# A change to a kernel

A Trainium2 kernel in raw Bass. Each change is traced through the code before it is run; then its result is given, and at the end why.

## The inputs

From the reference program:

~~~python
kernel_name = 'mk_gps_d2_gnn_r8_0b2cc1'
~~~

The reference program's inputs, by name, type and shape:

~~~text
x: float32 [6250, 256]
src: int32 [100000]
dst: int32 [100000]
edge_type_8: int32 [100000]
edge_weight: float32 [100000]
L0_gnn_w_in: float32 [256, 256]
L0_gnn_b_in: float32 [256]
L0_gnn_g_in: float32 [256]
L0_gnn_bt_in: float32 [256]
L0_gnn_w_l: float32 [3, 256, 256]
L0_gnn_a_s: float32 [3, 4, 64]
L0_gnn_a_d: float32 [3, 4, 64]
L0_gnn_b_l: float32 [3, 256]
L0_gnn_g_l: float32 [3, 256]
L0_gnn_bt_l: float32 [3, 256]
L0_mix_Wq: float32 [256, 256]
L0_mix_bq: float32 [256]
L0_mix_Wk: float32 [256, 256]
L0_mix_bk: float32 [256]
L0_mix_Wv: float32 [256, 256]
L0_mix_bv: float32 [256]
L0_mix_Wo: float32 [256, 256]
L0_mix_bo: float32 [256]
L0_mix_W1: float32 [256, 1024]
L0_mix_b1: float32 [1024]
L0_mix_W2: float32 [1024, 256]
L0_mix_b2: float32 [256]
L0_mix_ln1_g: float32 [256]
L0_mix_ln1_b: float32 [256]
L0_mix_ln2_g: float32 [256]
L0_mix_ln2_b: float32 [256]
L0_ffn_Wr: float32 [256, 8]
L0_ffn_br: float32 [8]
L0_ffn_W1: float32 [8, 256, 256]
L0_ffn_b1: float32 [8, 256]
L0_ffn_g1: float32 [8, 256]
L0_ffn_be1: float32 [8, 256]
L0_ffn_m1: float32 [8, 256]
L0_ffn_v1: float32 [8, 256]
L0_ffn_W2: float32 [8, 256, 256]
L0_ffn_b2: float32 [8, 256]
L0_ffn_g2: float32 [8, 256]
L0_ffn_be2: float32 [8, 256]
L0_ffn_m2: float32 [8, 256]
L0_ffn_v2: float32 [8, 256]
L0_ffn_Wo: float32 [8, 256, 256]
L0_ffn_bo: float32 [8, 256]
L1_gnn_weight: float32 [8, 8192]
L1_mix_Wqkv: float32 [768, 256]
L1_mix_ln1_g: float32 [256]
L1_mix_ln1_b: float32 [256]
L1_mix_W1: float32 [256, 256]
L1_mix_b1: float32 [256]
L1_mix_W2: float32 [256, 256]
L1_mix_b2: float32 [256]
L1_mix_ln2_g: float32 [256]
L1_mix_ln2_b: float32 [256]
L1_ffn_W_fx: float32 [256, 512]
L1_ffn_b_fx: float32 [512]
L1_ffn_W_x: float32 [256, 512]
L1_ffn_b_x: float32 [512]
L1_ffn_W_slice: float32 [64, 64]
L1_ffn_b_slice: float32 [64]
L1_ffn_W_q: float32 [64, 64]
L1_ffn_W_k: float32 [64, 64]
L1_ffn_W_v: float32 [64, 64]
L1_ffn_W_out: float32 [512, 256]
L1_ffn_b_out: float32 [256]
L1_ffn_temperature: float32 [1, 8, 1, 1]
~~~

## The kernel

This version passes the check below. Parts that the changes do not touch are left out, as marked.

~~~python
from contextlib import ExitStack
import numpy as np
import concourse.bass as bass
from concourse import mybir
F32 = mybir.dt.float32
F32R = mybir.dt.float32r
I32 = mybir.dt.int32
ALU = mybir.AluOpType
ACT = mybir.ActivationFunctionType
AX = mybir.AxisListType
P = 128
N_NODES = 6250
# ... lines 13 to 19 left out
UNITS = N_TILES // PAIR
UNROLL = 5
ROUNDS = UNITS // UNROLL
# ... lines 23 to 41 left out
class Count:
    def __init__(self, engine, sem):
        self.engine, self.sem, self.base, self.n = engine, sem, 0, 0
    def done(self, instruction):
        instruction.then_inc(self.sem, 1)
        self.n += 1
        self.engine.wait_ge(self.sem, self.base + self.n)
    def enter(self, i, per):
        self.before, self.per = self.base + self.n, per
# ... lines 51 to 84 left out
def build_tables(nc, io, dram, keep, gathers):
    with ExitStack() as stack:
# ... lines 87 to 128 left out
        before = sb("before", [P, N_TILES])
# ... lines 130 to 153 left out
        with nc.Block() as block:
# ... lines 155 to 186 left out
            def _(sp):
# ... lines 188 to 216 left out
                for b in range(BLOCKS):
                    sp.dma_start(dram["first"][b * P * P:(b + 1) * P * P, :].rearrange("(p e) q -> p (e q)", p=P),
# ... lines 219 to 436 left out
        nc.vector.wait_ge(self.s_rstd, n)
        nc.vector.wait_ge(self.s_centred, n)
        for i in range(PAIR):
            last = nc.vector.scalar_tensor_tensor(out[:, i, :], out[:, i, :], self.rstd[:, u, i:i + 1], shift[:, :], ALU.mult, ALU.add)
        return last
def transpose_pair(nc, bank, data, ident):
    for i in range(PAIR):
        for a in range(HALVES):
            last = nc.tensor.transpose(bank[:, a * D + i * P:a * D + i * P + P], data[:, i, a * P:(a + 1) * P], ident[:, :])
    return last
def project_pair(nc, bank, data_t, weight):
    for i in range(PAIR):
        for a in range(HALVES):
            last = nc.tensor.matmul(bank[:, i * D:(i + 1) * D], data_t[:, a, i * P:(i + 1) * P], weight[:, a, :],
                                    start=(a == 0), stop=(a == HALVES - 1))
    return last
def pair_rows(ap):
# ... lines 454 to 465 stand in the diff
    for q in range(2):
        for name in loads:
            part(name, (0, q))
    with sp.Fori(0, ROUNDS - 2) as r:
        for name, ahead in body or [(name, 0) for name in stores] + [(name, 2) for name in loads]:
            part(name, (r, ahead))
    for q in (2, 1):
        for name in stores:
            part(name, (ROUNDS - q, 0))
def slots(r):
    return [(u, r[0] * UNROLL + (r[1] * UNROLL + u + 1)) for u in range(UNROLL)]
def times(r, per):
    return r[0] * per + (r[1] + 1) * per
def pair_at(r, u):
    return bass.ds(r[0] * (UNROLL * PAIR) + (r[1] * UNROLL + u) * PAIR, PAIR)
class Ring:
    def __init__(self, banks, stages, ahead=()):
        self.banks, self.names, self.left, self.ahead = banks, list(stages), list(stages.values()), ahead
    def place(self, name, u):
        s, size = self.names.index(name) * UNROLL + u, len(self.banks)
        before, rounds_back = [q for q in range(s) if q % size == s % size], 0
# ... lines 487 to 489 left out
        shift = (self.names[q // UNROLL] in self.ahead) - (name in self.ahead)
# ... lines 491 to 502 left out
def flow(part, body):
    for k in range(-4, len(PAIR_GROUPS)):
        for name, ahead in body:
            if 0 <= k + ahead < len(PAIR_GROUPS):
                part(name, k + ahead)
# ... lines 508 to 511 left out
class PairRing:
    def __init__(self, banks, body, left):
        self.banks, self.left, self.order = banks, left, []
        flow(lambda name, g: self.order.extend((name, p) for p in pairs_of(g)), [(name, ahead) for name, ahead in body if name in left])
# ... lines 516 to 576 left out
class Projection:
    PE_BODY = [("turn", 0), ("project", 0)]
    def __init__(self, nc, space, io, dram, keep, gathers, layer, scores, banks):
# ... lines 580 to 599 left out
        self.first, self.first_pos = dram["first"], keep["first_pos"]
# ... lines 601 to 704 left out
    def all_sent(self, sp):
        for u in range(UNROLL):
            sp.wait_ge(self.s_sent[u], 16 * ROUNDS)
            sp.wait_ge(self.s_scatter[u][0], self.s_scatter[u][1] + 16 * PAIR * ROUNDS)
    def scatter_pool(self, pool, g):
        pairs = pairs_of(g)
        pool.wait_ge(self.s_sc, pairs[-1] + 1)
        for p in pairs:
            for t in range(p * PAIR, (p + 1) * PAIR):
                self.nc.gpsimd.indirect_dma_start(
                    out=self.first, out_offset=bass.IndirectOffsetOnAxis(ap=self.first_pos[:, t:t + 1], axis=0),
# ... lines 716 to 721 left out
    def part(self, nc, p, y):
        nc.scalar.activation(self.neg[:, p % UNROLL], y, ACT.Relu, scale=-1.0).then_inc(self.s_neg, 1)
# ... lines 724 to 729 left out
def gnn_input(nc, io, dram, keep, gathers, scores):
# ... lines 731 to 734 left out
    with ExitStack() as stack:
# ... lines 736 to 751 left out
        with nc.Block() as block:
            @block.sync
            def _(sp):
                def part(name, g):
                    for p in pairs_of(g):
                        u = p % UNROLL
                        if name == "load":
                            if p >= UNROLL:
                                sp.wait_ge(s_xn, p + 1 - UNROLL)
                            sp.dma_start(x[:, u, :, :], tiles[:, pair_tiles(p), :]).then_inc(s_x[u], 16)
                        elif name == "weights" and p == 0:
                            sp.dma_start(w[:, :, :], io["L0_gnn_w_in"].rearrange("(a p) n -> p a n", p=P)).then_inc(s_w, 16)
                            for n, t in rows.items():
                                sp.dma_start(t[:, :], rows_of(io[f"L0_gnn_{n}"])).then_inc(s_w, 16)
                            project.start_sp(sp)
                        elif name == "store":
                            sp.wait_ge(s_h, p + 1)
                            sp.dma_start(hidden[:, pair_tiles(p), :], h[:, u, :, :]).then_inc(s_sent[u], 16)
                        elif name == "send":
                            project.send(sp, p)
                flow(part, [("load", 3), ("weights", 3), ("store", 0), ("send", 0)])
                for u in range(UNROLL):
                    sp.wait_ge(s_sent[u], 16 * ROUNDS)
# ... lines 775 to 824 left out
                def part(name, g):
                    if name == "root0":
                        ln0.roots(nc, g)
                    elif name == "root1":
                        ln1.roots(nc, g)
                    for p in pairs_of(g):
                        if name == "turn0":
                            act.wait_ge(s_xt, p + 1)
                            nc.scalar.copy(xt[:, p % UNROLL].rearrange("p a n -> p (a n)"), ring.bank(name, p)[:, :]).then_inc(s_xtc, 1)
                        elif name == "turn":
                            project.turn_act(act, p)
                        elif name == "row":
                            project.project_act(act, p)
                        elif name == "elu":
                            act.wait_ge(s_ya, p + 1)
                            elu.part(nc, p, y[:, p % DEEP])
                    if name == "elu":
                        for p in pairs_of(g):
                            elu.exponent(nc, p)
# ... lines 844 to 849 left out
                def part(name, g):
                    if name == "turn" and g == 0:
                        project.start_pe(pe)
                    if name == "project0" and g == 0:
                        pe.wait_ge(s_w, 64)
                    for p in pairs_of(g):
                        u = p % UNROLL
                        if name == "turn0":
                            bank = ring.enter(pe, name, p)
                            pe.wait_ge(s_xn, p + 1)
                            transpose_pair(nc, bank, xn[:, u], keep["ident"]).then_inc(s_xt, 1)
                        elif name == "project0":
                            bank = ring.enter(pe, name, p)
                            pe.wait_ge(s_xtc, p + 1)
                            project_pair(nc, bank, xt[:, u], w).then_inc(s_y, 1)
                        elif name == "turn":
                            pe.wait_ge(s_h, p + 1)
                            project.turn_pe(pe, p, h[:, u])
                        elif name == "project":
                            project.project_pe(pe, p)
                flow(part, Projection.PE_BODY + INPUT_BODY)
def rounds_between(engine, part, first, body, last):
    def run(parts, at, k):
        before = 0
        for name, ahead, groups in parts + [(None, 0, 0)]:
            pairs = [((k[0], k[1], k[2] + q), p) for q in range(before) for p in range(Messages.GROUP // 2)]
            part(name, at(ahead), pairs)
            k, before = (k[0], k[1], k[2] + before), groups
# ... lines 878 to 884 stand in the diff
    def __init__(self, do_pair, turns):
        self.do_pair, self.turns = do_pair, turns
    def begin(self, name, pairs):
        self.pairs, self.done, self.turn, self.total = pairs, 0, 0, UNROLL * self.turns.get(name, 1)
    def slots(self, r):
        for u, n in slots(r):
            yield u, n
            self.turn += 1
            self.catch_up(len(self.pairs) * self.turn // self.total)
    def catch_up(self, n):
        while self.done < min(n, len(self.pairs)):
            self.do_pair(*self.pairs[self.done])
            self.done += 1
    def end(self):
        self.catch_up(len(self.pairs))
def next_group(at):
    return at[0], at[1], at[2] + 1
def groups_in(first, body, last):
    return sum(n for _, n in first) + (ROUNDS - 1) * sum(n for _, _, n in body) + sum(n for _, n in last)
class Messages:
# ... lines 905 to 925 left out
    def beyond(self, at, j):
        return isinstance(at[0], int) and self.number(at, self.GROUP, j) >= self.n_steps
# ... lines 928 to 967 left out
    def wait_all(self, engine):
        engine.wait_ge(self.s_acc, 2 * self.BANKS + self.n_steps)
# ... lines 970 to 985 left out
class MixSums:
    DVE_AT = {0: "stats", 4: "add", 2: "aggr", 9: "scale", 19: "neg", 24: "phi"}
    ACT_AT = {6: "root", 13: "turn", 19: "va0", 21: "exp", 23: "va1"}
    PE_AT = {8: "turn0", 9: "turn1", 13: "k0", 14: "k1", 15: "v0", 16: "v1", 26: "kv0", 27: "kv1"}
    def __init__(self, nc, space, io, dram, keep, cfg, kv_sum, ones):
# ... lines 991 to 1002 left out
        self.bank = [space.ps(f"side{i}", [P, 512]) for i in range(3)]
# ... lines 1004 to 1009 left out
    def phases(self, iterations):
        whole = UNITS // 2
        return [(0, 1, "first"), (1, whole - 1, "both"), (whole, 1, "half")] + [(i, 1, "") for i in range(whole + 1, iterations)]
# ... lines 1013 to 1019 left out
    def sp(self, sp, c, it, tags):
        after = self.pair_no(it, c) + 1
        if tags in ("first", "both"):
# ... lines 1023 to 1030 left out
    def dve(self, dve, t, it, tags):
# ... lines 1032 to 1034 left out
        if name == "add" and tags and not (tags == "first" and t < WINDOW):
# ... lines 1036 to 1071 left out
    def act(self, act, t, it, tags):
        nc, keep = self.nc, self.keep
        i, n, active = self.place(t, it, tags)
        name = self.ACT_AT.get(i) if active else None
# ... lines 1076 to 1094 left out
    def pe(self, pe, t, it, tags):
        nc = self.nc
        i, n, active = self.place(t, it, tags)
        name = self.PE_AT.get(i) if active else None
        if not name:
            return
        part, j = name[:-1], int(name[-1])
# ... lines 1102 to 1108 left out
        elif part in ("k", "v"):
# ... lines 1110 to 1128 left out
class MixPairs:
# ... lines 1130 to 1132 left out
    ACT_AT = {8: ["root0"], 15: ["turn"], 20: ["exp"], 30: ["att_turn"], 41: ["root1", "root2"], 48: ["y1_turn"],
              50: ["relu0"], 52: ["relu1"], 55: ["relu2"], 1: ["relu3"]}
    PE_AT = {10: ["turn0"], 11: ["turn1"], 14: ["q0"], 15: ["q1"], 20: ["den"], 21: ["num0"], 22: ["num1"], 25: ["att_turn0"], 26: ["att_turn1"],
             30: ["out0"], 31: ["out1"], 44: ["y1_turn0"], 45: ["y1_turn1"]}
    PE_AT |= {48 + k: [f"up{k}"] for k in range(8)}
    PE_AT |= {t: [f"down{k}"] for k, t in enumerate((2, 3, 4, 5, 6, 7, 8, 9, 12, 13, 16, 17, 18, 19, 23, 24))}
    BACK = {"add2", "stats2", "aggr2", "centre2", "finish2", "total", "root2", "relu3"} | {f"down{k}" for k in range(16)}
    def __init__(self, nc, space, io, dram, keep, cfg, kv_sum, ones, first_pair, n_pairs):
# ... lines 1141 to 1162 left out
        self.bank = [space.ps(f"side{i}", [P, 512]) for i in range(3)]
# ... lines 1164 to 1192 left out
    def pair(self, it, ahead):
        return bass.ds(it[0] * PAIR + (self.first_pair + it[1] + ahead) * PAIR, PAIR)
# ... lines 1195 to 1326 left out
    def act(self, act, t, it, tags):
        nc, s0, s1, s2 = self.nc, *self.bank
        for name in self.names(self.ACT_AT, t, tags):
# ... lines 1330 to 1358 left out
    def pe(self, pe, t, it, tags):
        nc, s0, s1, s2, ident = self.nc, *self.bank, self.keep["ident"]
        for name in self.names(self.PE_AT, t, tags):
# ... lines 1362 to 1429 left out
def gat_messages(nc, io, dram, keep, gathers, layer, acc, side_of):
# ... lines 1431 to 1443 left out
    PE_AT = dict(zip((7, 10, 13, 16, 19, 24), "ABCDEF"))
    ACT_AT = dict(zip((20, 22), "EF"))
    with ExitStack() as stack:
# ... lines 1447 to 1466 left out
        side = side_of(space, ones)
        stage, rest = side.stage[:, :, :], side.rest[:, :, :, :].rearrange("p j i d -> p (j i d)")
# ... lines 1469 to 1471 left out
        bank_e, bank_c, bank_w = side.bank
# ... lines 1473 to 1482 left out
        first = dram["first"].rearrange("(k e) q -> k (e q)", e=P)
# ... lines 1484 to 1498 left out
        def beyond(w, i):
            return isinstance(w[0], int) and number(w) * W + i >= STEPS
        phases = side.phases(ITERATIONS)
        def program(engine, softmax_part, sum_step, at, side_part, loop=True):
            def iteration(it, tags, last):
                for c in range(B):
                    v, w = (it[0], it[1] * B + c), (it[0], it[1] * B + c + 1)
                    for i in range(W):
                        if i in at and not (last and c == B - 1):
                            softmax_part(at[i], w)
                        if tags:
                            side_part(engine, c * W + i, it, tags)
                        sum_step(v, i)
            for i in sorted(at):
                softmax_part(at[i], (0, 0))
            for start, count, tags in phases:
                if count == 1 or not loop:
                    for k in range(start, start + count):
                        iteration((0, k), tags, k == ITERATIONS - 1)
                else:
                    with engine.Fori(0, count) as r:
                        iteration((r, start), tags, False)
        with nc.Block() as block:
# ... lines 1522 to 1539 left out
            def _(sp):
                for k in range(BLOCKS):
# ... lines 1542 to 1544 left out
                    sp.dma_start(d_step[k % 3].rearrange("p e q -> p (e q)"), first[rows, :]).then_inc(s_block, 16)
# ... lines 1546 to 1554 left out
                side.start_sp(sp)
                for w in range(3):
                    flags_in((0, w))
                def iteration(it, tags):
                    for c in range(B):
                        side.sp(sp, c, it, tags)
                        w = (it[0], it[1] * B + c + 3)
                        if not isinstance(it[0], int) or w[1] < WINDOWS:
                            flags_in(w)
                for start, count, tags in side.sp_phases(ITERATIONS):
                    if count == 1:
                        iteration((0, start), tags)
                    else:
                        with sp.Fori(0, count) as r:
                            iteration((r, start), tags)
            @block.vector
            def _(dve):
# ... lines 1572 to 1600 left out
                side.start_dve(dve)
# ... lines 1602 to 1604 left out
                def softmax_part(name, w):
# ... lines 1606 to 1655 left out
                def sum_step(v, i):
# ... lines 1657 to 1703 left out
                program(dve, softmax_part, sum_step, DVE_AT, side.dve, loop=False)
                side.end_dve(dve)
            @block.scalar
            def _(act):
                def softmax_part(name, w):
# ... lines 1709 to 1712 left out
                    else:
                        act.wait_ge(s_diff, n)
                        nc.scalar.activation(weight[:, :], weight[:, :], ACT.Exp).then_inc(s_exp, 1)
                def sum_step(v, i):
                    b = v[1] % B
                    if beyond(v, i):
                        return
                    if i == 0:
                        act.wait_ge(s_weights, number(v) + 1)
                    for h in range(H):
                        rows = got[:, b, i, h * GAT_DIM:(h + 1) * GAT_DIM]
                        last = nc.scalar.activation(rows, rows, ACT.Copy, scale=got[:, b, i, D + h:D + h + 1])
                    last.then_inc(s_scaled, 1)
                act.wait_ge(s_zero, 1)
                nc.scalar.copy(acc[:, :, :], zeros[:, :].unsqueeze(1).to_broadcast([P, N_TILES, GAT_SUM])).then_inc(s_zero, 1)
                for k in range(BLOCKS):
                    act.wait_ge(s_d_turn, k + 1)
# ... lines 1730 to 1736 stand in the diff
                    n = number(w) + 1
                    if name == "A":
                        pe.wait_ge(s_e, n)
                        nc.tensor.transpose(control[0:WH, 0:P], e[:, :, :].rearrange("p k h -> p (k h)"), ident[:, :]).then_inc(s_et, 1)
                    elif name == "B":
                        pe.wait_ge(s_fwd, n)
                        nc.tensor.transpose(ROW, seg[:, P - 1:P], ident[0:WH, 0:WH]).then_inc(s_fwd_row, 1)
                    elif name == "C":
                        pe.wait_ge(s_chain, n)
                        pe.sem_inc(s_turns, 1)
                        nc.tensor.transpose(COL, chain[:, 0, 0:W, :].rearrange("o k h -> o (k h)"), ident[0:1, 0:1]).then_inc(s_carry, 1)
                    elif name == "D":
                        pe.wait_ge(s_back, n)
                        nc.tensor.transpose(ROW, top[:, 0:1], ident[0:WH, 0:WH]).then_inc(s_back_row, 1)
                    elif name == "E":
                        pe.wait_ge(s_back_chain, n)
                        pe.sem_inc(s_turns, 1)
# ... lines 1754 to 1761 left out
                def sum_step(v, i):
# ... lines 1763 to 1773 left out
                for k in range(BLOCKS):
                    pe.wait_ge(s_d_last, k + 1)
                    if k:
                        pe.wait_ge(s_d_chain, k)
                    nc.tensor.transpose(bank_c[0:H, 0:P], d_step[k % 3][:, P - 1, :], ident[:, :]).then_inc(s_d_row, 1)
                    if k:
                        pe.wait_ge(s_d_spread, k)
                        if k >= 2:
                            pe.wait_ge(s_d_edge, k - 1)
                        for h in range(H):
                            last = nc.tensor.transpose(bank_e[:, h * P:(h + 1) * P], d_step[(k - 1) % 3][:, :, h], ident[:, :])
                        last.then_inc(s_d_turn, 1)
                    pe.wait_ge(s_d_chain, k + 1)
                    nc.tensor.transpose(bank_w[:, 0:H], d_chain[:, 0:P], ident[0:H, 0:H]).then_inc(s_d_col, 1)
                pe.wait_ge(s_d_spread, BLOCKS)
                pe.wait_ge(s_d_edge, BLOCKS - 1)
                for h in range(H):
# ... lines 1791 to 1797 stand in the diff
    ACT_BODY = [("root", 1), ("turn", 0), ("elu", 2), ("row", 0), ("scale", 3)]
    DEEP = 2 * UNROLL
    with ExitStack() as stack:
        space = Space(nc, stack, f"gf{layer}")
        sb, sem = space.sb, space.sem
        rows = {n: sb(n, [P, D]) for n in (("g_l",) if layer else ("b_l", "g_l"))}
        feat, old, y = (sb(n, [P, DEEP, PAIR, D]) for n in ("feat", "old", "y"))
        h = sb("h", [P, UNROLL, PAIR, D])
        e_self, e_top, of_edges, of_self, den = (sb(n, [P, N_TILES, H]) for n in ("e_self", "e_top", "of_edges", "of_self", "den"))
        ln = GroupNorm(space, "ln", keep["eps"])
        elu = Elu(space, "elu")
        project = None if last_layer else Projection(nc, space, io, dram, keep, gathers, layer + 1, scores, 7)
        s_w, s_scaled, s_y, s_yf, s_yb, s_elu, s_h, s_dve, s_fall, s_factors = (
            sem(n) for n in ("s_w", "s_scaled", "s_y", "s_yf", "s_yb", "s_elu", "s_h", "s_dve", "s_fall", "s_factors"))
        s_feat, s_old, s_sent = space.sems("s_feat", DEEP), space.sems("s_old", DEEP), space.sems("s_sent", UNROLL)
        tiles, hidden = pair_rows(dram["feat"][layer % 2]), pair_rows(dram["hidden"])
        def landed(p):
            return 16 * (p // DEEP + 1)
        with nc.Block() as block:
            @block.sync
            def _(sp):
                def part(name, g):
                    if name == "weights":
                        if g == 0:
                            for n, t in rows.items():
                                sp.dma_start(t[:, :], rows_of(io[f"L0_gnn_{n}"][layer])).then_inc(s_w, 16)
                            if project:
                                project.start_sp(sp)
                        return
                    for p in pairs_of(g):
                        if name == "feat":
                            if p >= DEEP:
                                sp.wait_ge(s_yf, p + 1 - DEEP)
                            sp.dma_start(feat[:, p % DEEP, :, :], tiles[:, pair_tiles(p), 0:D]).then_inc(s_feat[p % DEEP], 16)
                        elif name == "old":
                            if p >= DEEP:
                                sp.wait_ge(s_h, p + 1 - DEEP)
                            sp.dma_start(old[:, p % DEEP, :, :], hidden[:, pair_tiles(p), :]).then_inc(s_old[p % DEEP], 16)
                        elif name == "store":
                            sp.wait_ge(s_h, p + 1)
                            sp.dma_start(hidden[:, pair_tiles(p), :], h[:, p % UNROLL, :, :]).then_inc(s_sent[p % UNROLL], 16)
                        elif project:
                            project.send(sp, p)
                flow(part, [("store", 0), ("feat", 4), ("weights", 4), ("old", 3), ("send", 0)])
                for u in range(UNROLL):
                    sp.wait_ge(s_sent[u], 16 * ROUNDS)
# ... lines 1844 to 1917 left out
                def part(name, g):
                    if name == "root":
                        ln.roots(nc, g)
                        return
                    for p in pairs_of(g):
                        if name == "scale":
                            act.wait_ge(s_feat[p % DEEP], landed(p))
                            for i in range(PAIR):
                                for k in range(H):
                                    one = feat[:, p % DEEP, i, k * GAT_DIM:(k + 1) * GAT_DIM]
                                    last = nc.scalar.activation(one, one, ACT.Copy, scale=of_self[:, p * PAIR + i, k:k + 1])
                            last.then_inc(s_scaled, 1)
                        elif name == "elu":
                            act.wait_ge(s_yf if layer else s_yb, p + 1)
                            elu.part(nc, p, y[:, p % DEEP])
                        elif name == "turn" and project:
                            project.turn_act(act, p)
                        elif name == "row" and project:
                            project.project_act(act, p)
                    if name == "elu":
                        for p in pairs_of(g):
                            elu.exponent(nc, p)
                flow(part, ACT_BODY)
            @block.tensor
            def _(pe):
                if project is None:
                    return
                project.start_pe(pe)
                def part(name, g):
                    for p in pairs_of(g):
                        if name == "turn":
                            pe.wait_ge(s_h, p + 1)
                            project.turn_pe(pe, p, h[:, p % UNROLL])
                        else:
                            project.project_pe(pe, p)
                flow(part, Projection.PE_BODY)
SUMS_PARTS = ([("norm", 1), ("turn", 2)], [("k", 0, 1), ("v", 0, 1), ("norm", 1, 2), ("kv", 0, 1), ("turn", 1, 1)],
              [("k", 1), ("v", 1), ("kv", 1)])
SUMS_TURNS = {"norm": 4}
def linear_attention_sums(nc, io, dram, keep, cfg, kv_sum, messages_of=None):
    with ExitStack() as stack:
# ... lines 1959 to 1964 left out
        xt = sb("xt", [P, UNROLL, HALVES, PAIR * P])
        k = sb("k", [P, UNROLL, PAIR, D])
        neg = sb("neg", [P, UNROLL, PAIR, D])
        v = sb("v", [P, UNROLL, PAIR, D])
        va = sb("va", [P, UNROLL, PAIR, HALVES, P + 1])
        bank = [space.ps(f"bank{u}", [P, 512]) for u in range(6)]
        messages = messages_of(space, groups_in(*SUMS_PARTS)) if messages_of else None
        ln = Normalise(space, "ln", keep["eps"])
        s_x = space.sems("s_x", UNROLL)
        (s_w, s_added, s_xn, s_xt, s_xtc, s_k, s_kb, s_neg, s_exp, s_phi, s_v, s_vb, s_va, s_kv, s_zero, s_turn, s_turned) = (
            sem(n) for n in ("s_w", "s_added", "s_xn", "s_xt", "s_xtc", "s_k", "s_kb", "s_neg", "s_exp", "s_phi", "s_v", "s_vb",
                             "s_va", "s_kv", "s_zero", "s_turn", "s_turned"))
        tiles = pair_rows(cfg["x"])
        turned = cfg["Wqkv"] is not None
        n_w = 1 if turned else 4
        ring = Ring(bank, {"k": s_kb, "v": s_vb, "kv": s_added, "turn": s_xtc}, ahead=["turn"])
        def node_rows(name, u):
            return ring.bank(name, u)[:, :].rearrange("p (i d) -> p i d", i=PAIR)
# ... lines 1983 to 1989 stand in the diff
                    if name:
                        part(name, r)
                    pace.end()
                rounds_between(engine, paced, first, body, last)
        with nc.Block() as block:
            @block.sync
            def _(sp):
                if turned:
                    sp.dma_start(raw[:, :, :], cfg["Wqkv"][D:3 * D, :].rearrange("(b p) i -> p b i", p=P)).then_inc(s_w, 16)
                else:
                    sp.dma_start(wk[:, :, :], cfg["Wk"].rearrange("(a p) n -> p a n", p=P)).then_inc(s_w, 16)
                    sp.dma_start(wv[:, :, :], cfg["Wv"].rearrange("(a p) n -> p a n", p=P)).then_inc(s_w, 16)
                    sp.dma_start(bk[:, :], rows_of(cfg["bk"])).then_inc(s_w, 16)
                    sp.dma_start(bv[:, :], rows_of(cfg["bv"])).then_inc(s_w, 16)
                with sp.Fori(0, ROUNDS) as r:
                    for u, n in slots((r, 0)):
                        sp.wait_ge(s_xt, n)
                        sp.dma_start(x[:, u, :, :], tiles[:, pair_at((r, 0), u), :]).then_inc(s_x[u], 16)
            @block.vector
            def _(dve):
# ... lines 2010 to 2018 left out
                pace = Pace(messages and (lambda at, p: messages.pair_dve(dve, at, p)), SUMS_TURNS)
# ... lines 2020 to 2052 left out
                if messages:
                    messages.start_dve(dve)
                run(dve, part, pace)
            if messages:
                @block.gpsimd
                def _(pool):
                    messages.pool(pool)
# ... lines 2060 to 2066 left out
                def part(name, r):
                    for u, n in slots(r):
                        if name == "norm":
                            ln.root(nc, u, n)
                        elif name == "turn":
                            act.wait_ge(s_xt, n + UNROLL)
                            nc.scalar.copy(xt[:, u].rearrange("p a n -> p (a n)"), ring.bank(name, u)[:, :]).then_inc(s_xtc, 1)
                        elif name == "k":
                            act.wait_ge(s_neg, n)
                            nc.scalar.activation(neg[:, u], neg[:, u], ACT.Exp).then_inc(s_exp, 1)
                        elif name == "v":
                            act.wait_ge(s_vb, n + UNROLL)
                            for i in range(PAIR):
                                mask = keep["mask"][:, bass.ds(r[0] * (UNROLL * PAIR) + ((r[1] * UNROLL + u) * PAIR + i), 1)]
                                nc.scalar.activation(va[:, u, i, :, 0:P], v[:, u, i, :].rearrange("p (a d) -> p a d", a=HALVES), ACT.Copy,
                                                     scale=mask)
                                last = nc.scalar.copy(va[:, u, i, :, P:P + 1], mask.unsqueeze(1).to_broadcast([P, HALVES, 1]))
                            last.then_inc(s_va, 1)
                run(act, part)
            @block.tensor
            def _(pe):
# ... lines 2088 to 2095 left out
                pace = Pace(messages and (lambda at, p: messages.pair_pe(pe, at, p)), {})
                pace.begin(None, [])
                def part(name, r):
                    for u, n in pace.slots(r):
                        if name in ring.names:
                            unit(name, r, u, n)
# ... lines 2102 to 2119 left out
                if messages:
                    messages.start_pe(pe)
                run(pe, part, pace)
LAYER1_PARTS = ([("norm", 2), ("turn", 1), ("q", 2), ("den", 1), ("num", 2), ("norm1", 0)],
                [("y1_turn", 0, 1), ("norm", 1, 2), ("ff0", 0, 1), ("turn", 1, 2), ("q", 1, 1), ("den", 1, 2), ("ff_out", 0, 1),
                 ("num", 1, 2), ("norm1", 1, 1), ("tail", 0, 2)],
                [("y1_turn", 2), ("ff0", 2), ("ff_out", 2), ("tail", 1)])
LAYER1_TURNS = {"norm": 4, "norm1": 5, "tail": 5}
def linear_attention_and_messages(nc, io, dram, keep, gathers, kv_sum, acc, first_group):
# ... lines 2129 to 2132 left out
    first, body, last_parts = LAYER1_PARTS
    with ExitStack() as stack:
# ... lines 2135 to 2156 left out
        names = ("s_w", "s_xn", "s_xt", "s_xtc", "s_q", "s_neg", "s_pos", "s_exp", "s_phi", "s_den", "s_z0", "s_z", "s_num", "s_att", "s_y",
                 "s_y1", "s_y1t", "s_y1c", "s_ff", "s_ffc", "s_o2", "s_y2", "s_y2a", "s_done", "s_kv", "s_turn", "s_turned", "s_ones", "s_y1f")
        (s_w, s_xn, s_xt, s_xtc, s_q, s_neg, s_pos, s_exp, s_phi, s_den, s_z0, s_z, s_num, s_att, s_y,
         s_y1, s_y1t, s_y1c, s_ff, s_ffc, s_o2, s_y2, s_y2a, s_done, s_kv, s_turn, s_turned, s_ones, s_y1f) = (sem(n) for n in names)
        banks = [space.ps(f"bank{i}", [P, 512]) for i in range(6)]
        left = {"y1_turn": s_y1c, "ff0": s_ffc, "turn": s_xtc, "q": s_pos, "den": s_z0, "ff_out": s_y2, "num": s_att}
        assert list(left) == [n for n, _, _ in body if n in left]
        ring = Ring(banks, left, ahead=[n for n, ahead, _ in body if ahead and n in left])
        messages = Messages(nc, space, keep, gathers, dram["rel_feat"], acc, first_group, groups_in(*LAYER1_PARTS))
        tiles = pair_rows(cfg["x"])
        loads = [(raw[:, 0:2], cfg["Wqkv"][0:D, :].rearrange("(b p) i -> p b i", p=P)),
                 (raw[:, 2:4], cfg["W1"].rearrange("(b p) i -> p b i", p=P)),
                 (raw[:, 4:6], cfg["W2"].rearrange("(b p) i -> p b i", p=P)),
                 (b1[:, :], cfg["b1"].rearrange("(a p) -> p a", p=P)), (b2[:, :], cfg["b2"].unsqueeze(0))]
        loads += [(t[:, :], rows_of(cfg[n])) for n, t in rows.items()]
        def node_rows(name, u):
            return ring.bank(name, u)[:, :].rearrange("p (i d) -> p i d", i=PAIR)
# ... lines 2174 to 2180 stand in the diff
                if name:
                    part(name, r)
                pace.end()
            rounds_between(engine, paced, *LAYER1_PARTS)
        with nc.Block() as block:
            @block.sync
            def _(sp):
                with nc.allow_non_contiguous_dma(reason="biases by partition"):
                    for to, frm in loads:
                        sp.dma_start(to, frm).then_inc(s_w, 16)
                with sp.Fori(0, ROUNDS) as r:
                    for u, n in slots((r, 0)):
                        sp.wait_ge(s_xn, n)
                        sp.dma_start(x[:, u, :, :], tiles[:, pair_at((r, 0), u), :]).then_inc(s_x[u], 16)
                sp.wait_ge(s_done, UNITS)
                messages.wait_all(sp)
                sp.dma_start(pair_rows(cfg["out"]), acc[:, :, :]).then_inc(s_sent, 16)
                sp.wait_ge(s_sent, 16)
            @block.gpsimd
            def _(pool):
                messages.pool(pool)
            @block.vector
            def _(dve):
# ... lines 2204 to 2210 left out
                messages.start_dve(dve)
                dve.wait_ge(s_w, 16 * len(loads))
                pace = Pace(lambda at, p: messages.pair_dve(dve, at, p), LAYER1_TURNS)
                def part(name, r):
# ... lines 2215 to 2259 left out
                    elif name == "ff_out":
# ... lines 2261 to 2263 left out
                    elif name == "tail":
# ... lines 2265 to 2276 left out
                        if pace.pairs:
                            messages.settle(dve, *pace.pairs[-1])
# ... lines 2279 to 2316 left out
                            last.then_inc(s_ffc, 1)
                        elif name == "tail":
                            ln2.root(nc, u, n)
                plain(act, part)
            @block.tensor
            def _(pe):
                pe.wait_ge(s_w, 16 * len(loads))
                for j in range(6):
                    for h in range(HALVES):
                        last = nc.tensor.transpose(banks[j][:, h * P:(h + 1) * P], raw[:, j, h * P:(h + 1) * P], keep["ident"][:, :])
                    last.then_inc(s_turn, 1)
                pe.wait_ge(s_turned, 6)
                pe.wait_ge(s_kv, 1)
                pe.wait_ge(s_ones, 1)
                messages.start_pe(pe)
                pace = Pace(lambda at, p: messages.pair_pe(pe, at, p), {})
                def part(name, r):
                    for u, n in pace.slots(r):
# ... lines 2335 to 2341 stand in the diff
                    else:
                        b = ring.enter(pe, name, u, n)
                    if name == "turn":
                        pe.wait_ge(s_xn, n + UNROLL)
                        transpose_pair(nc, b, xn[:, u], keep["ident"]).then_inc(s_xt, 1)
                    elif name == "q":
                        pe.wait_ge(s_xtc, n + UNROLL)
                        for a in range(HALVES):
                            for k in range(HALVES):
                                last = nc.tensor.matmul(b[:, a * D:(a + 1) * D], wq[:, k, a * P:(a + 1) * P], xt[:, u, k, :],
                                                        start=(k == 0), stop=(k == HALVES - 1))
                        last.then_inc(s_q, 1)
                    elif name == "den":
                        pe.wait_ge(s_phi, n)
                        for i in range(PAIR):
                            for a in range(HALVES):
                                c = 8 * i + 4 * a
                                last = nc.tensor.matmul(b[:, c:c + 4], xt[:, u, a, i * P:(i + 1) * P], ks[:, a, :], start=True, stop=True)
# ... lines 2360 to 2376 left out
                    elif name == "ff_out":
# ... lines 2378 to 2458 left out
def relation_features(nc, io, dram, keep, acc, logit):
# ... lines 2460 to 2463 left out
    with ExitStack() as stack:
# ... lines 2465 to 2483 left out
        with nc.Block() as block:
            @block.sync
            def _(sp):
                product.load_weight(sp)
                def part(name, r):
                    for u, n in slots(r):
                        if name == "load":
                            sp.wait_ge(s_xt, n)
                            rows = pair_at(r, u)
                            sp.dma_start(acc[:, rows, :], tiles[:, rows, :]).then_inc(s_x[u], 16)
                        elif name == "store":
                            sp.wait_ge(s_out, piece_no(r, u, len(pieces) - 1) + BANKS)
                            for i in range(PAIR):
                                t = bass.ds(r[0] * (UNROLL * PAIR) + ((r[1] * UNROLL + u) * PAIR + i), 1)
                                sp.dma_start(to[:, t, :, :].rearrange("p t r d -> p (t r) d"), out[:, u, i, :, :]).then_inc(s_sent[u], 16)
                        else:
                            sp.wait_ge(s_sent[u], times(r, 32))
                            sp.sem_inc(s_free, 1)
# ... lines 2502 to 2512 left out
                with sp.Fori(0, ROUNDS - 2) as r:
                    for name, ahead in (("store", 0), ("done", 0), ("load", 2)):
                        part(name, (r, ahead))
                for q in (2, 1):
                    for name in ("store", "done"):
                        part(name, (ROUNDS - q, 0))
                sp.wait_ge(s_tab, 32)
            @block.vector
            def _(dve):
# ... lines 2522 to 2525 left out
                def part(name, r):
                    if name == "norm":
                        for u, n in slots(r):
                            dve.wait_ge(s_x[u], times(r, 16))
                            ln.statistics(nc, u, n, acc[:, pair_at(r, u), :])
                        for u, n in slots(r):
                            ln.aggregate(nc, u, n)
                        for u, n in slots(r):
                            ln.invert(nc, u, n)
                        for u, n in slots(r):
                            dve.wait_ge(s_xt, n)
                            ln.scale(nc, u, n, x[:, u], acc[:, pair_at(r, u), :]).then_inc(s_xn, 1)
                rounds(dve, part, FIRST, BODY, LAST)
                product.scaled(nc, dve, bank)
            @block.scalar
            def _(act):
                act.sem_inc(s_out, BANKS)
                act.sem_inc(s_xtc, UNROLL)
                def part(name, r):
                    for u, n in slots(r):
                        if name == "norm":
                            ln.root(nc, u, n)
                        elif name == "turn":
                            act.wait_ge(s_xt, n + UNROLL)
                            nc.scalar.copy(xt[:, u].rearrange("p a n -> p (a n)"), ring.bank(name, u)[:, :]).then_inc(s_xtc, 1)
                        elif name == f"unit{u}":
                            act.wait_ge(s_free, n)
                            for p, (i, a, g) in enumerate(pieces):
                                act.wait_ge(s_mm, piece_no(r, u, p))
                                nc.scalar.copy(out[:, u, i, 4 * g:4 * g + 4, a * P:(a + 1) * P],
                                               bank[p % BANKS][:, :].rearrange("p (r o) -> p r o", r=4)).then_inc(s_out, 1)
                rounds(act, part, FIRST, BODY, LAST)
            @block.tensor
            def _(pe):
# ... lines 2560 to 2562 left out
                def part(name, r):
                    for u, n in slots(r):
                        if name == "turn":
                            pe.wait_ge(s_xn, n + UNROLL)
                            transpose_pair(nc, ring.enter(pe, name, u, n), x[:, u], keep["ident"]).then_inc(s_xt, 1)
                        elif name == f"unit{u}":
                            pe.wait_ge(s_xtc, n + UNROLL)
                            for p, (i, a, g) in enumerate(pieces):
                                pe.wait_ge(s_out, piece_no(r, u, p))
                                nc.tensor.matmul(bank[p % BANKS][:, :], xt[:, u, a, i * P:(i + 1) * P],
                                                 w[:, a, 4 * g:4 * g + 4, :].rearrange("p r o -> p (r o)"), start=True, stop=True).then_inc(s_mm, 1)
                rounds(pe, part, FIRST, BODY, LAST)
                pe.wait_ge(s_out, piece_no((ROUNDS - 1, 0), UNROLL - 1, len(pieces) - 1) + BANKS)
# ... lines 2576 to 2582 left out
def expert_mixture(nc, io, dram, keep):
# ... lines 2584 to 2589 left out
    with ExitStack() as stack:
# ... lines 2591 to 2613 left out
        bank1 = [space.ps(f"first{i}", [P, 512]) for i in range(2)]
# ... lines 2615 to 2664 left out
        with nc.Block() as block:
            @block.sync
            def _(sp):
# ... lines 2668 to 2694 left out
                with sp.Fori(0, N_U // 2 - 1) as r:
# ... lines 2696 to 2705 left out
            def _(dve):
# ... lines 2707 to 2784 left out
                def unit(n, s, m, next_loaded, size=QUAD, cutting=False):
                    gates(n, s, size)
                    for e in range(E + 2):
                        if e == E and next_loaded is not None:
# ... lines 2789 to 2799 left out
                        if e == 2 and next_loaded is not None:
                            front_start(1 - s, next_loaded)
                        if e == 3 and next_loaded is not None:
                            front_statistics(1 - s)
                        if e == 5 and next_loaded is not None:
# ... lines 2805 to 2822 left out
                with dve.Fori(0, N_U // 2 - 1) as r:
# ... lines 2824 to 2831 left out
            def _(act):
# ... lines 2833 to 2878 left out
                with act.Fori(0, N_U // 2 - 1) as r:
# ... lines 2880 to 2885 left out
            def _(pe):
# ... lines 2887 to 2952 left out
                with pe.Fori(0, N_U // 2 - 1) as r:
# ... lines 2954 to 2971 left out
def slice_weights(nc, io, dram, keep, logit, tokens, slice_t, sums):
# ... lines 2973 to 2977 left out
    with ExitStack() as stack:
# ... lines 2979 to 3013 left out
        with nc.Block() as block:
            @block.sync
            def _(sp):
# ... lines 3017 to 3025 left out
                with sp.Fori(1, ROUNDS) as r:
                    load_x(r)
            @block.vector
            def _(dve):
# ... lines 3030 to 3070 left out
                rounds(dve, part, FIRST, BODY, LAST)
# ... lines 3072 to 3078 left out
            def _(act):
# ... lines 3080 to 3083 left out
                def part(name, r):
                    for u, n in slots(r):
                        if name == "norm":
                            ln.root(nc, u, n)
                        elif name == "turn":
                            act.wait_ge(s_xt, n)
                            nc.scalar.copy(xt[:, u].rearrange("p a n -> p (a n)"), early.bank(name, u)[:, :]).then_inc(s_xtc, 1)
                        elif name in ("logit0", "logit1"):
                            i = int(name[-1])
                            act.wait_ge(s_sub[i], n)
                            nc.scalar.activation(sw[:, u, i], sw[:, u, i], ACT.Exp).then_inc(s_exp[i], 1)
                        elif name in ("sum0", "sum1"):
                            i = int(name[-1])
                            act.wait_ge(s_swt[i], n + U)
                            nc.scalar.copy(slice_t[:, tile_at(r, u, i), :].rearrange("p t n -> p (t n)"), late.bank(name, u)[:, :]).then_inc(s_swtc[i], 1)
                        elif name == "copy":
                            act.wait_ge(s_xn, n + U)
                            act.wait_ge(s_swt[1], n)
                            nc.scalar.copy(xs[:, u, :, 0:D - 1], xn[:, u, :, 0:D - 1]).then_inc(s_copied, 1)
                rounds(act, part, FIRST, BODY, LAST)
            @block.tensor
            def _(pe):
# ... lines 3106 to 3133 left out
                rounds(pe, part, FIRST, BODY, LAST)
# ... lines 3135 to 3245 left out
def slice_output(nc, io, dram, slice_t, spread, out):
    J = INNER // P
    with ExitStack() as stack:
# ... lines 3249 to 3259 left out
        with nc.Block() as block:
            @block.sync
            def _(sp):
# ... lines 3263 to 3265 left out
                with sp.Fori(0, ROUNDS - 1) as r:
# ... lines 3267 to 3275 left out
                r = ROUNDS - 1
# ... lines 3277 to 3286 left out
                for u in range(UNROLL):
                    sp.wait_ge(s_sent[u], 16 * ROUNDS)
            @block.gpsimd
            def _(pool):
                pool.sem_inc(s_free, UNROLL)
                pool.wait_ge(s_w, 16)
                with pool.Fori(0, ROUNDS) as r:
# ... lines 3294 to 3297 left out
            def _(act):
                with act.Fori(0, ROUNDS) as r:
# ... lines 3300 to 3303 left out
            def _(pe):
                pe.sem_inc(s_mm, UNROLL)
                with pe.Fori(0, ROUNDS) as r:
# ... lines 3307 to 3315 left out
            def _(dve):
                with dve.Fori(0, ROUNDS) as r:
# ... lines 3318 to 3321 left out
def scratch(nc):
    shapes = {"x0": ((N_PAD, D), F32), "x1": ((N_PAD, D), F32), "x2": ((N_PAD, D), F32), "x3": ((N_PAD, D), F32),
              "first": ((STEPS_PAD * P, GAT_HEADS), F32), "hidden": ((N_PAD, D), F32),
# ... lines 3325 to 3393 left out
~~~

## The check

Each version is built for the chip and then run in the instruction-level simulator with its race detector on. The run must end, and the outputs must be finite and agree with the reference within bounds. A version can fail by a data race, a semaphore race, a deadlock, NaN or inf, wrong values, a read of memory that it has not written, or a refusal by the build. The simulator fills memory that was never written with NaN and refuses most reads of bytes that still belong to an earlier tile. The race detector takes semaphore waits and drains, with what follows from them, as order. Queue order serves between TensorE's matmuls and transposes, except in the row-tile case below; on another engine it does not order a compute instruction's write after an earlier compute instruction's read, whatever the distance. It also counts as data races, when nothing orders them, two engines on one PSUM bank and 32-partition quadrant, reads included; two matmuls from different row tiles of one tiling mode into one bank and quadrant; and two Pool instructions in which different Q7 cores both read or both write the same 16 partitions, the cores being counted from each operand's start partition. A wait on an engine's compute instruction covers its earlier compute instructions. Most reads of SBUF or PSUM bytes last written under another tensor's name are refused, padding included.

## Change 1, to the kernel above

~~~diff
--- before.py
+++ after.py
@@ -454,12 +454,17 @@
     return ap.rearrange("(t p) d -> p t d", p=P)
 def both(rows):
     return rows.unsqueeze(1).to_broadcast([P, PAIR, rows.shape[-1]])
-def rounds(engine, part, first, body, last):
+def rounds(engine, part, first, body, last, loop=True):
     for name in first:
         part(name, (0, 0))
-    with engine.Fori(0, ROUNDS - 1) as r:
-        for name, ahead in body:
-            part(name, (r, ahead))
+    if loop:
+        with engine.Fori(0, ROUNDS - 1) as r:
+            for name, ahead in body:
+                part(name, (r, ahead))
+    else:
+        for r in range(ROUNDS - 1):
+            for name, ahead in body:
+                part(name, (r, ahead))
     for name in last:
         part(name, (ROUNDS - 1, 0))
 def loads_ahead(sp, part, loads, stores, body=None):
@@ -878,7 +883,7 @@
         return k
     k = run([(name, 0, n) for name, n in first], lambda ahead: (0, 0), (0, 0, 0))[2]
     per = sum(n for _, _, n in body)
-    with engine.Fori(0, ROUNDS - 1) as r:
+    for r in range(ROUNDS - 1):
         run(body, lambda ahead: (r, ahead), (r, per, k))
     run([(name, 0, n) for name, n in last], lambda ahead: (ROUNDS - 1, 0), (0, 0, k + per * (ROUNDS - 1)))
 class Pace:
@@ -1730,7 +1735,7 @@
                     nc.scalar.copy(d_edge[:, k * P:(k + 1) * P, :].rearrange("p k h -> p h k"),
                                    bank_e[:, :].rearrange("p (h k) -> p h k", h=H)).then_inc(s_d_edge, 1)
                 side.start_act(act)
-                program(act, softmax_part, sum_step, ACT_AT, side.act)
+                program(act, softmax_part, sum_step, ACT_AT, side.act, loop=False)
             @block.tensor
             def _(pe):
                 def softmax_part(name, w):
@@ -1791,7 +1796,7 @@
                     last = nc.tensor.transpose(bank_e[:, h * P:(h + 1) * P], d_step[(BLOCKS - 1) % 3][:, :, h], ident[:, :])
                 last.then_inc(s_d_turn, 1)
                 side.start_pe(pe)
-                program(pe, softmax_part, sum_step, PE_AT, side.pe)
+                program(pe, softmax_part, sum_step, PE_AT, side.pe, loop=False)
 def gat_finish(nc, io, dram, keep, gathers, layer, scores, acc, last_layer):
     H = GAT_HEADS
     DVE_BODY = [("moments", 1), ("sums", 2), ("finish", 1), ("scores", 0), ("total", 2)]
@@ -1983,7 +1988,7 @@
         def run(engine, part, pace=None):
             first, body, last = SUMS_PARTS
             if messages is None or pace is None:
-                rounds(engine, part, [n for n, _ in first], [(n, a) for n, a, _ in body], [n for n, _ in last])
+                rounds(engine, part, [n for n, _ in first], [(n, a) for n, a, _ in body], [n for n, _ in last], loop=messages is None)
             else:
                 def paced(name, r, pairs):
                     pace.begin(name, pairs)
@@ -2174,7 +2179,7 @@
         def by_head(ap):
             return ap.rearrange("p i (h d) -> p (i h) d", d=MIX_DIM)
         def plain(engine, part):
-            rounds(engine, part, [n for n, _ in first], [(n, a) for n, a, _ in body], [n for n, _ in last_parts])
+            rounds(engine, part, [n for n, _ in first], [(n, a) for n, a, _ in body], [n for n, _ in last_parts], loop=False)
         def run(engine, part, pace):
             def paced(name, r, pairs):
                 pace.begin(name, pairs)
@@ -2335,7 +2340,7 @@
                         if name in ring.names:
                             unit(name, r, u, n)
                 def unit(name, r, u, n):
-                    if name == "ff_out" and isinstance(r[0], int):
+                    if name == "ff_out" and isinstance(r[0], int) and r[0] == ROUNDS - 1:
                         pe.wait_ge(s_y1c, UNROLL + UNITS)
                         pe.wait_ge(s_ffc, UNROLL + UNITS)
                         b = ring.bank(name, u)
~~~

### Trace

1. The diff, hunk by hunk.
 - `rounds` gains `loop=True`; with False the body runs in Python with `(r, ahead)`, r an int.
 - `rounds_between` replaces `engine.Fori(0, ROUNDS - 1)` by `range(ROUNDS - 1)`; it touches `at` and the group counter `k`.
 - `gat_messages`: the ACT program, then the PE program, get `loop=False`.
 - `linear_attention_sums.run`: `loop=messages is None`.
 - `linear_attention_and_messages.plain`: `loop=False`.
 - PE `unit`: the special `ff_out` path now also asks `r[0] == ROUNDS - 1`.
 - No buffer, bank, semaphore or shape is new.

2. Trip counts. N_NODES = 6250 gives 49 tiles of 128 rows. UNITS = N_TILES // PAIR and UNROLL = 5 must divide evenly, so N_TILES = 50 with PAIR = 2 fits: UNITS = 25 and ROUNDS = 5. The printed lines do not show N_TILES itself. The removed loops would then have 4 trips, r = 0..3. The code growth is modest and no SBUF is added.

3. `rounds` arithmetic. `slots(r)` gives `r[0] * UNROLL + (r[1] * UNROLL + u + 1)`. For r = (0, 1), n = 6..10; for (2, 0), n = 11..15; for (3, 1), n = 21..25; for the last (4, 0), n = 21..25. A register r of the same value produces the same numbers. `pair_at` and the `mask` slice use `bass.ds` on the same products; `part(name, (0, 0))` and `(ROUNDS - 1, 0)` already send ints through these helpers. Slots u do not depend on r. Do any waits leave with the Fori? No printed wait or increment stood in the loop construct itself; every one lies in `part`. Whether the builder's loop end drained the engine is not shown, so no fault can rest on it.

4. Does any code take "r is an int" to mean "first or last"? This is the main suspicion, since body trips now pass ints. The printed tests are `Messages.beyond`, `beyond` in `gat_messages`, the SP window test and the `ff_out` test. They are taken in turn below.

5. `ff_out` on PE. Under the old test, body trips r = 0..3 with ahead 0 would have taken the special path and waited for `s_y1c` at UNROLL + UNITS = 30 in the first trip, which would be unreachable then. The diff adds `r[0] == ROUNDS - 1`. Body trips give r[0] = 0, 1, 2, 3, none equal to 4, so they reach `ring.enter(pe, name, u, n)` as in the looped form. The last list calls `part(name, (4, 0))` and takes the special path. `ff_out` is absent from the first list. `rounds_between` forms `lambda ahead: (r, ahead)`, so ahead never enters r[0]. The guard separates exactly the old two cases.

6. `ring.enter` in the body. It receives only name, u and n. For `turn`, ahead 1, trip 0: n = 6..10, an int where an expression stood. Part of `place` and all of `enter` are left out. `turn`, `q`, `den` and `num` already enter with ints 1..5 from the first list, and `y1_turn` and `ff0` with 21..25 from the last. Nothing printed in `place` looks at the type of n.

7. `Messages.beyond`. It tests `isinstance(at[0], int) and self.number(at, self.GROUP, j) >= self.n_steps`. Formerly in-loop groups never counted as beyond; now they are judged by number. For LAYER1_PARTS, the first list holds 2+1+2+1+2+0 = 8 groups, the body 1+2+1+2+1+2+1+2+1+2 = 15, the last 2+2+2+1 = 7, so `groups_in` = 8 + 60 + 7 = 75. Body groups are 8..67. In trip 0 they are 8..22, in trip 2 they are 38..52, in trip 3 they are 53..67. Could a group in 53..67 now be skipped by one engine and done by another? `pair_dve` and `pair_pe` both go through `rounds_between`, which receives the same `(r, per, k)` for both, so both would take the same decision. `wait_all` waits for `s_acc` at `2 * self.BANKS + self.n_steps`, the number of real steps. A step that the looped form executed and that is truly beyond would have been an extra; skipping it removes no counted step. The formula in `number` and the Pool loop are left out.

8. The group counter in `rounds_between`. The call `run(body, ..., (r, per, k))` starts each trip with the same k, and r multiplies per. With r = 0, k = 8, per = 15 for layer 1, trip 1 begins at 15 + 8 = 23, one past trip 0's last group 22. The last run starts at `k + per * (ROUNDS - 1)` = 68. `run` rebinds its own parameter k, so the outer k stays 8. The lambda is called within the same trip, so late binding of r does not matter. For SUMS_PARTS: first 3, body 0+0+2+0+1... from `("k",0,1), ("v",0,1), ("norm",1,2), ("kv",0,1), ("turn",1,1)` is 6, last 3: 3 + 24 + 3 = 30, contiguous as well.

9. `Pace`. `begin` resets `done` and `turn`; `end` drains the pairs. The order of pairs and slots is the same whether the trips loop or unroll. `messages.settle(dve, *pace.pairs[-1])` takes the same `at` values; its body is left out.

10. ACT in `linear_attention_sums`. With messages, `run(act, part)` uses `rounds(..., loop=False)`; DVE and PE use `rounds_between`. Without messages, all three stay in `rounds` with `loop=True`. The condition tests the local `messages`, defined before `run` is called. SP keeps `sp.Fori(0, ROUNDS)` and waits `s_xt` at the same n. A mix of looped and unrolled engines shares only semaphore values, which are unchanged.

11. `gat_messages`. In the looped form `iteration((r, start), tags, False)` gives v = (r, start * B + c); in the unrolled form it = (0, k), v = (0, k * B + c). `v[1] % B` is c in both, so `got[:, b, i, ...]` picks the same slot. `last` is true only at k = ITERATIONS - 1. DVE already ran `loop=False` and handled (0, k) against ACT and PE in (r, start). Had DVE skipped a step there that ACT did not, the two would have disagreed in the passing version; now all three evaluate the same ints.

12. Side parts. `MixPairs.pair` computes `it[0] * PAIR + (first_pair + it[1] + ahead) * PAIR`: (r, start) and (0, start + r) give the same rows. `place` and `pair_no` are left out, but they serve DVE with (0, k) already, and tags come from the same phase tuple. SP stays on `side.sp_phases`. The PE `sem_inc(s_turns, 1)` counts are the same per window.

13. Ordering on each engine. The instruction stream per engine is the same sequence with the same waits; PSUM banks pass by the same `left` semaphores. No operand changes dtype, partition or memory.

14. Weighing. The riskiest new place is the integer r in the body: any hidden type test would treat body trips as edges. The printed one that would deadlock, `ff_out`, is closed by `r[0] == ROUNDS - 1`; `beyond` is decided identically on both engines. What remains is unseen type tests in omitted parts. The forecast is a pass.

Verdict before the run: it passes the check (chance of passing: 82 in 100).

### Result

The version passed the check.

## Why change 1 passed

A near version deadlocked:

~~~text
DeadlockException: Deadlock detected!
simulate(): machine quiescent with 16 timeline(s) still parked — deadlock:
  core 0 I-104462: parked on SemWait { wait: SyncWait { sync_type: semaphore, id: 125, ant_name: Some("mix1b_s_xn"), wait_mode: sem_ge_reg, wait_value: None, wait_reg: Some("SP_tmp_86047") }, receive_overhead_ns: 0 }
  core 0 I-86554: parked on SemWait { wait: SyncWait { sync_type: semaphore, id: 154, ant_name: Some("mix1b_m_sum"), wait_mode: sem_ge_imm, wait_value: Some(76), wait_reg: None }, receive_overhead_ns: 8 }
[cut]
~~~

From that version to this one:

~~~diff
--- before.py
+++ after.py
@@ -455,10 +455,15 @@
 def both(rows):
     return rows.unsqueeze(1).to_broadcast([P, PAIR, rows.shape[-1]])
-def rounds(engine, part, first, body, last):
+def rounds(engine, part, first, body, last, loop=True):
     for name in first:
         part(name, (0, 0))
-    with engine.Fori(0, ROUNDS - 1) as r:
-        for name, ahead in body:
-            part(name, (r, ahead))
+    if loop:
+        with engine.Fori(0, ROUNDS - 1) as r:
+            for name, ahead in body:
+                part(name, (r, ahead))
+    else:
+        for r in range(ROUNDS - 1):
+            for name, ahead in body:
+                part(name, (r, ahead))
     for name in last:
         part(name, (ROUNDS - 1, 0))
@@ -1984,5 +1989,5 @@
             first, body, last = SUMS_PARTS
             if messages is None or pace is None:
-                rounds(engine, part, [n for n, _ in first], [(n, a) for n, a, _ in body], [n for n, _ in last])
+                rounds(engine, part, [n for n, _ in first], [(n, a) for n, a, _ in body], [n for n, _ in last], loop=messages is None)
             else:
                 def paced(name, r, pairs):
@@ -2175,5 +2180,5 @@
             return ap.rearrange("p i (h d) -> p (i h) d", d=MIX_DIM)
         def plain(engine, part):
-            rounds(engine, part, [n for n, _ in first], [(n, a) for n, a, _ in body], [n for n, _ in last_parts])
+            rounds(engine, part, [n for n, _ in first], [(n, a) for n, a, _ in body], [n for n, _ in last_parts], loop=False)
         def run(engine, part, pace):
             def paced(name, r, pairs):
@@ -2336,5 +2341,5 @@
                             unit(name, r, u, n)
                 def unit(name, r, u, n):
-                    if name == "ff_out" and isinstance(r[0], int):
+                    if name == "ff_out" and isinstance(r[0], int) and r[0] == ROUNDS - 1:
                         pe.wait_ge(s_y1c, UNROLL + UNITS)
                         pe.wait_ge(s_ffc, UNROLL + UNITS)
~~~

The place most likely to break is `unit` on PE in `linear_attention_and_messages`. Once `rounds_between` runs `for r in range(ROUNDS - 1)`, body trips carry an int, so `isinstance(r[0], int)` no longer means the last list. Added `r[0] == ROUNDS - 1` restores that: body trips have r[0] below `ROUNDS - 1` and take `ring.enter(pe, name, u, n)`.

The near version already had the int loop but the old test. In trip 0, `ff_out` then executes `pe.wait_ge(s_y1c, UNROLL + UNITS)`. That total needs the `y1_turn` transposes of every later round, which PE itself issues after this wait. PE parks, and the others follow.

The message prints waits on `mix1b_s_xn` (SP's load loop `sp.wait_ge(s_xn, n)`) and on `mix1b_m_sum` at 76. PE's own wait is not among the printed lines, so these are likely downstream of it. The three hunks that unroll `rounds` are not shown to matter for the deadlock (each alone not run).

The deciding rule comes from the code: an engine cannot pass a wait whose increments depend on instructions it has yet to issue.

On a chip. No chip run of this version is shown, and a pass in the simulator leaves that open.

The trace in hindsight. The forecast was right. Step 5 decided it: it names the old test, the wait reached in the first trip, and the condition that keeps body trips out.

Step 8 writes the SUMS body as "0+0+2+0+1..."; the group counts are 1+1+2+1+1 = 6. Its totals 6 and 30 are right. Step 4 says the four tests "are taken in turn below", but the SP window test is never taken up; the SP program is unedited.

Step 2's four trips hold only for the loops of `rounds` and `rounds_between`. The loops that the two `gat_messages` hunks remove take their counts from `side.phases`, and `MixSums.phases` prints `whole - 1`, which is 11 with UNITS = 25. The forecast does not rest on that number.

Step 2's N_TILES, step 6's `enter` and part of `place`, step 7's `number`, step 9's `settle` and step 12's `place` and `pair_no` rest on left-out lines. The pass settles those doubts for this run in the simulator only.

To carry over. When a register loop is unrolled in Python, find every `isinstance(..., int)` test that stood for "first or last" and check that body trips still take the looped path, above all where the edge path waits for a whole-run semaphore total.
